# A change to a kernel

A Trainium2 kernel in raw Bass. Each change is traced through the code before it is run; then its result is given, and at the end why.

## The inputs

From the reference program:

~~~python
kernel_name = 'mk_adj_resnorm_d2_adj_r2_2f5a1f'
_drawn_inputs = setup_inputs
def setup_inputs(seed: int=0):
    np.random.seed(seed)
    _w = jnp.asarray
    def _rec_inputs():
        import jax
        import jax.numpy as jnp
        _gk = jax.random.key(seed)
        x = -9.806e-05 + 1 * jax.random.normal(jax.random.fold_in(_gk, 1), (4096, 64), jnp.float32)
        _a = jax.random.bernoulli(jax.random.fold_in(_gk, 2), 0.000488281, (4096, 4096))
        _a = jnp.logical_or(_a, jnp.swapaxes(_a, -1, -2))
        _a = jnp.logical_or(_a, jnp.eye(4096, dtype=bool))
        adj = _a.astype(jnp.int32)
        return (x, adj)
    x, adj = _rec_inputs()
    def _L0_gnn_setup():
        import jax, jax.numpy as jnp
        import numpy as np
        N = 4096
        D = 64
        NEG_INF = -9000000000000000.0
        LEAKY_SLOPE = 0.01
        key = jax.random.key(seed)
        k1, k2, k3 = jax.random.split(key, 3)
        h = jax.random.normal(k1, (N, D), dtype=jnp.float32)
        adj = jax.random.randint(k2, (N, N), 0, 2, dtype=jnp.int32)
        bound = float(np.sqrt(6.0 / (2 * D + 1)))
        a = jax.random.uniform(k3, (2 * D, 1), dtype=jnp.float32, minval=-bound, maxval=bound)
        return {'h': h, 'adj': adj, 'a': a}
    _L0_gnn_all = _L0_gnn_setup()
    _L0_gnn_in = {k: v for k, v in _L0_gnn_all.items() if k in ('a',)}
    del _L0_gnn_all
    def _L1_gnn_setup():
        import jax, jax.numpy as jnp
        import numpy as np
        ALPHA = 0.2
        NEG_INF = -9000000000000000.0
        key = jax.random.key(seed)
        k1, k2, k3, k4 = jax.random.split(key, 4)
        N, F_IN, F_OUT = (512, 64, 64)
        h = jax.random.normal(k1, (N, F_IN), dtype=jnp.float32)
        adj = jax.random.randint(k2, (N, N), 0, 2, dtype=jnp.int32)
        lim_W = 1.414 * np.sqrt(6.0 / (F_IN + F_OUT))
        W = jax.random.uniform(k3, (F_IN, F_OUT), minval=-lim_W, maxval=lim_W, dtype=jnp.float32)
        lim_a = 1.414 * np.sqrt(6.0 / (2 * F_OUT + 1))
        a = jax.random.uniform(k4, (2 * F_OUT, 1), minval=-lim_a, maxval=lim_a, dtype=jnp.float32)
        return {'h': h, 'adj': adj, 'W': W, 'a': a}
    _L1_gnn_all = _L1_gnn_setup()
    _L1_gnn_in = {k: v for k, v in _L1_gnn_all.items() if k in ('W', 'a')}
    del _L1_gnn_all
    return {'x': x, 'adj': adj, 'L0_gnn_a': _L0_gnn_in['a'], 'L1_gnn_W': _L1_gnn_in['W'], 'L1_gnn_a': _L1_gnn_in['a']}
def setup_inputs(seed=0):
    import zlib
    import numpy as np
    out = dict(_drawn_inputs(seed))
    spreads = {}
    factors = {}
    for name, (base, spread) in spreads.items():
        noise = np.random.default_rng([zlib.crc32(name.encode()), seed]).standard_normal(out[name].shape)
        drawn = base * np.exp(spread * noise) if base else spread * noise
        out[name] = jnp.asarray(drawn.astype(out[name].dtype))
    for name, factor in factors.items():
        out[name] = (out[name] * factor).astype(out[name].dtype)
    return out
~~~

## The kernel

This version passes the check below. Parts that the changes do not touch are left out, as marked.

~~~python
from contextlib import ExitStack
import concourse.bass as bass
from concourse import mybir
P = 128
N = 4096
F = 64
NQ = 8
TI = 4
KB = 8
NB = 4
ROWS = TI * P
HALF = N // 2
VCOLS = 1792
FD = F + 1
SPLIT = 3
WC = SPLIT * FD
SR = 4
MR = 2
SLOPE = (0.01, 0.2)
EPS = 1e-5
NO_EDGE = 0x30
EPI = (13, 17)
EARLY = 6 * NB
WEIGH_V, WEIGH_A = 6, 4
ALU = mybir.AluOpType
ACT = mybir.ActivationFunctionType
AX = mybir.AxisListType
# ... lines 28 to 30 left out
I32 = mybir.dt.int32
U32 = mybir.dt.uint32
U16 = mybir.dt.uint16
U8 = mybir.dt.uint8
I8 = mybir.dt.int8
def fast_attention(nc, x, adj, a0, w1, a1, x1_dram, out):
    with ExitStack() as ctx:
        def sb(name, shape, dt):
            return ctx.enter_context(nc.sbuf_tensor(name, shape, dt))
        def ps(name, shape, dt):
            return ctx.enter_context(nc.psum_tensor(name, shape, dt))
        def sem(name):
            return ctx.enter_context(nc.semaphore(name))
        mask_t = sb("mask_t", [P, NQ, KB, TI, P], U32)
        stage = sb("stage", [P, 2 * HALF + 2 * HALF // NB], U32)
        neg = sb("neg", [P, SR, ROWS, NB], I8)
        pos = sb("pos", [P, MR, ROWS, NB], I8)
        wmov = sb("wmov", [P, KB * NB, 2 * WC], BF16)
# ... lines 49 to 54 left out
        ident = sb("ident", [P, P], F32)
# ... lines 56 to 73 left out
        mv = sb("mv", [P, TI, 2], F32)
        def spare(q, half):
            flat = mask_t[:, q, :, :, :].rearrange("p k t i -> p (k t i)").bitcast(F32)
            return flat[:, half * NQ * TI * F:(half + 1) * NQ * TI * F].rearrange("p (t d) -> p t d", d=F)
        x_all, s_prod, d_prod = spare(NQ - 1, 0), spare(NQ - 1, 1), spare(NQ - 2, 0)
        acc = [ps(f"acc{t}", [P, 512], F32) for t in range(TI)]
        tb = ps("tb", [P, 4, P], F32)
        pg = ps("pg", [P, 512], F32)
        srcb = ps("srcb", [P, 2, 512], F32)
        x_landed = sem("x_landed")
        val_landed = sem("val_landed")
        w_landed = sem("w_landed")
        adj_landed = [sem(f"adj_landed{i}") for i in range(2)]
# ... lines 87 to 102 left out
        turned = sem("turned")
        masked = sem("masked")
# ... lines 105 to 127 left out
        mm_done = sem("mm_done")
# ... lines 129 to 132 left out
        bn_part = sem("bn_part")
        bn_done = sem("bn_done")
        elu_exp = sem("elu_exp")
        adj_v = adj.rearrange("(q t p) (h j) -> q t h p j", t=TI, p=P, h=2)
        x_v = x.rearrange("(q t p) d -> q p t d", t=TI, p=P)
        x1_v = x1_dram.rearrange("(q t p) d -> q p t d", t=TI, p=P)
        out_v = out.rearrange("(q t p) d -> q p t d", t=TI, p=P)
        adj_in = stage[:, 0:2 * HALF].bitcast(I32).rearrange("p (s j) -> p s j", s=2)
        enc = stage[:, 2 * HALF:].bitcast(F32).rearrange("p (s w) -> p s w", s=2)
        enc8 = stage[:, 2 * HALF:].bitcast(U8).rearrange("p (s w) -> p s w", s=2)
        w_early = stage[:, 0:EARLY * WC].bitcast(BF16).rearrange("p (c w) -> p c w", w=2 * WC)
        neg16 = neg[:, :, :, :].rearrange("p r i b -> p r (i b)").bitcast(U16)
        pos16 = pos[:, :, :, :].rearrange("p r i b -> p r (i b)").bitcast(U16)
        neg8 = neg[:, :, :, :].bitcast(FP8)
        pos8 = pos[:, :, :, :].bitcast(FP8)
        part = scr[:, 0, :].rearrange("p (t s c) -> p t s c", t=TI, s=2)
        num = scr[:, 1, 0:TI * FD].rearrange("p (t c) -> p t c", t=TI)
        tmp = scr[:, 1, TI * FD:2 * TI * FD].rearrange("p (t c) -> p t c", t=TI)
        zero_row, den, rden, var, rstd, mhalf = (small[:, i, :] for i in range(6))
        def weighed(layer, c0, c1):
            return (w_early if layer == 1 and c1 <= EARLY else wmov)[:, c0:c1]
        def wide(col, c):
            return col.unsqueeze(2).broadcast_to([P, TI, c])
        def later(count):
            return not isinstance(count, int) or count > 0
        def apart(eng, count):
            if not isinstance(count, int):
                eng.nop(nofuse=True)
        def is_first(q):
            return isinstance(q, int) and q == 0
        def is_last(q):
            return isinstance(q, int) and q == NQ - 1
        def all_supertiles(eng, body):
            for layer in range(2):
                body(layer, 0)
                with eng.Fori(1, NQ - 1) as q:
                    body(layer, q)
                body(layer, NQ - 1)
        def prepares(layer, q):
            return layer == 0 and not is_last(q)
        def before(layer, q):
            if is_first(q):
                return None if layer == 0 else (0, NQ - 1, NQ - 1)
            return layer, q - 1, NQ * layer + q - 1
        block = ctx.enter_context(nc.Block())
        @block.sync
        def _(sp):
            sp.dma_start(x_all, x.rearrange("(t p) d -> p t d", p=P)).then_inc(x_landed, 16)
            sp.dma_start(att0[:, :, :], a0.rearrange("(s d) o -> o s d", s=2).partition_broadcast(P)
                         .rearrange("p o s d -> p (o s) d")).then_inc(w_landed, 16)
            def load_adj(q, k):
                if later(KB * q + k - 1):
                    sp.wait_ge(enc_vec, KB * q + k - 1)
                    sp.wait_ge(enc_pool, KB * q + k - 1)
                sp.dma_start(adj_in[:, k % 2, :], adj_v[q, k // 2, k % 2]).then_inc(adj_landed[k % 2], 16)
            load_adj(0, 0)
            for k in range(KB):
                sp.dma_start(val[:, NB * k:NB * (k + 1), 0:F], x.rearrange("(k p b) d -> k p b d", p=P, b=NB)[k])\
                    .then_inc(val_landed, 16)
            for half in range(2):
                sp.dma_start(att1[:, half:half + 1], a1[half * F:(half + 1) * F, :]).then_inc(w_landed, 16)
            sp.dma_start(wl1[:, 0:F], w1).then_inc(w_landed, 16)
            for k in range(1, KB):
                load_adj(0, k)
            def store(layer, q):
                sp.wait_ge(pdone[layer], EPI[layer] * (q + 1))
                sp.dma_start((x1_v if layer == 0 else out_v)[q], xout[:, :, :]).then_inc(stored, 16)
            def load_resid(layer, q):
                if layer == 1:
                    sp.wait_ge(stored, 16 * NQ)
                sp.dma_start(resid[:, :, :], (x_v if layer == 0 else x1_v)[q]).then_inc(res_landed, 16)
            def body(layer, q):
                if prepares(layer, q):
                    for k in range(KB):
                        load_adj(q + 1, k)
                if before(layer, q) is not None:
                    store(*before(layer, q)[0:2])
                load_resid(layer, q)
            all_supertiles(sp, body)
            store(1, NQ - 1)
            sp.wait_ge(stored, 16 * 2 * NQ)
        @block.gpsimd
        def _(pool):
            nc.gpsimd.memset(ident[:, :], 0.0).then_inc(ident_zero, 1)
            nc.gpsimd.memset(ones[:, :], 1.0).then_inc(ones_set, 1)
            nc.gpsimd.memset(mhalf, -0.5).then_inc(ones_set, 1)
            pool.wait_ge(ident_zero, 1)
            nc.gpsimd.affine_select(out=ident[:, :], in_=ident[:, :], compare_op=ALU.not_equal, fill=1.0,
                                    base=0, pattern=[[-1, P]], channel_multiplier=1).then_inc(ident_set, 1)
            nc.gpsimd.memset(val[:, :, F:FD], 1.0).then_inc(ones_col, 1)
            pool.wait_ge(ones_set, 2)
            def encode(q, k):
                pool.wait_ge(adj_landed[k % 2], 16 * (4 * q + k // 2 + 1))
                if later(KB * q + k - 1):
                    pool.wait_ge(turned, KB * q + k - 1)
                apart(pool, q)
                nc.gpsimd.tensor_scalar(enc8[:, k % 2, VCOLS:HALF], adj_in[:, k % 2, VCOLS:HALF], 0.0, float(NO_EDGE),
                                        ALU.is_gt, ALU.add).then_inc(enc_pool, 1)
            def epilogue_sums(layer, q, Q):
                done, base = pdone[layer], EPI[layer] * q
                numf, tmpf = num[:, :, 0:F], tmp[:, :, 0:F]
                pool.wait_ge(acc_free, TI * (Q + 1))
                pool.wait_ge(a_set, 2 * (layer + 1))
                nc.gpsimd.tensor_tensor(num, part[:, :, 0, :], wide(acol[:, layer, 0, q, :], FD), ALU.mult)\
                    .then_inc(done, 1)
                nc.gpsimd.tensor_tensor(tmp, part[:, :, 1, :], wide(acol[:, layer, 1, q, :], FD), ALU.mult)\
                    .then_inc(done, 1)
                pool.wait_ge(done, base + 2)
                nc.gpsimd.tensor_tensor(num, num, tmp, ALU.add).then_inc(done, 1)
            def epilogue_empty_rows(layer, q, Q):
                done, base = pdone[layer], EPI[layer] * q
                numf, tmpf = num[:, :, 0:F], tmp[:, :, 0:F]
                pool.wait_ge(done, base + 3)
                apart(pool, q)
                nc.gpsimd.tensor_scalar(zero_row, num[:, :, F], 0.0, None, ALU.is_equal).then_inc(done, 1)
                pool.wait_ge(done, base + 4)
                nc.gpsimd.tensor_tensor(den, num[:, :, F], zero_row, ALU.add).then_inc(done, 1)
                pool.wait_ge(mean_set, layer + 1)
                nc.gpsimd.tensor_tensor(tmpf, wide(zero_row, F), meanv[:, :].unsqueeze(1)
                                        .broadcast_to([P, TI, F]), ALU.mult).then_inc(done, 1)
                pool.wait_ge(done, base + 6)
                nc.gpsimd.tensor_tensor(numf, numf, tmpf, ALU.add).then_inc(done, 1)
            def epilogue_divide(layer, q, Q):
                done, base = pdone[layer], EPI[layer] * q
                numf, tmpf = num[:, :, 0:F], tmp[:, :, 0:F]
# ... lines 258 to 261 left out
                if layer == 1:
# ... lines 263 to 265 left out
                    apart(pool, q)
                    nc.gpsimd.tensor_scalar(numf, numf, 0.0, None, ALU.max).then_inc(done, 1)
                    pool.wait_ge(elu_exp, q + 1)
                    apart(pool, q)
                    nc.gpsimd.tensor_scalar(tmpf, tmpf, -1.0, None, ALU.add).then_inc(done, 1)
                    pool.wait_ge(done, base + 11)
                    nc.gpsimd.tensor_tensor(numf, numf, tmpf, ALU.add).then_inc(done, 1)
                    pool.wait_ge(done, base + 12)
                pool.wait_ge(res_landed, 16 * (Q + 1))
                nc.gpsimd.tensor_tensor(numf, numf, resid[:, :, :], ALU.add).then_inc(done, 1)
            def epilogue_norm(layer, q, Q):
                done, end = pdone[layer], EPI[layer] * (q + 1)
                numf = num[:, :, 0:F]
                pool.wait_ge(bn_done, TI * (Q + 1))
                apart(pool, q)
                nc.gpsimd.tensor_scalar(var, mv[:, :, 1], EPS, None, ALU.add).then_inc(done, 1)
                pool.wait_ge(done, end - 3)
                nc.gpsimd.tensor_tensor(rstd, var, mhalf, ALU.pow).then_inc(done, 1)
                nc.gpsimd.tensor_tensor(numf, numf, wide(mv[:, :, 0], F), ALU.subtract).then_inc(done, 1)
                pool.wait_ge(done, end - 1)
                if later(Q):
# ... lines 287 to 289 left out
                elif later(q):
                    pool.wait_ge(rows_turned, q)
                nc.gpsimd.tensor_tensor(xout[:, :, :], numf, wide(rstd, F), ALU.mult).then_inc(done, 1)
            for k in range(KB):
                encode(0, k)
            def body(layer, q):
                prep, done = prepares(layer, q), before(layer, q)
                stages = {2: epilogue_sums, 3: epilogue_empty_rows, 4: epilogue_divide, 6: epilogue_norm}
                for k in range(KB):
                    if prep:
                        encode(q + 1, k)
                    if done is not None and k in stages:
                        stages[k](*done)
            all_supertiles(pool, body)
# ... lines 304 to 308 left out
        def _(act):
            act.wait_ge(wt_turned, 1)
            nc.scalar.copy(wl1[:, F:2 * F], pg[0:F, 0:F]).then_inc(wt_copied, 1)
            def exps_of_d(layer, c0, c1, n):
                act.wait_ge(dcen_set, n + 1)
                nc.scalar.activation(bcol[:, 0, c0:c1], dcen[:, c0:c1], ACT.Exp).then_inc(b_set, 1)
                nc.scalar.activation(bcol[:, 1, c0:c1], dcen[:, c0:c1], ACT.Exp, scale=SLOPE[layer])\
                    .then_inc(b_set, 1)
            def exps_of_s(layer):
                act.wait_ge(scen_set, 2 * (layer + 1))
                for side, scale in ((0, 1 - SLOPE[layer]), (1, SLOPE[layer] - 1)):
                    nc.scalar.activation(acol[:, layer, side, :, :].rearrange("p q t -> p (q t)"),
                                         scen[:, side, :], ACT.Exp, scale=scale).then_inc(a_set, 1)
            def round_parts(layer, g):
                w = weighed(layer, NB * g, NB * g + NB)
                for lot in range(2):
                    for side in range(2):
                        c = side * WC + lot * FD
                        act.wait_ge(w_vec, WEIGH_V * (NQ * layer + g) + 2 * lot + side + 1)
                        nc.scalar.copy(w[:, :, c:c + FD], prod[:, side, :, :]).then_inc(w_act, 1)
            def copy_turned(g):
                act.wait_ge(rows_turned, g + 1)
                if later(g):
                    act.wait_ge(projected, g)
                nc.scalar.copy(xt[:, :], pg[0:F, :]).then_inc(xt_set, 1)
            def elu(q):
                act.wait_ge(pdone[1], EPI[1] * q + 9)
                nc.scalar.activation(tmp[:, :, 0:F], tmp[:, :, 0:F], ACT.Exp).then_inc(elu_exp, 1)
            def body(layer, q):
                Q = NQ * layer + q
                done = before(layer, q)
                for k in range(KB):
                    if layer == 0 and is_first(q):
                        round_parts(0, k)
                    u = KB * Q + k
                    if k == 0:
                        act.wait_ge(spread, Q + 1)
                    if later(u - SR + 1):
                        act.wait_ge(mm_done, u - SR + 1)
                    apart(act, q)
                    for b in range(NB):
                        c = NB * k + b
                        if layer == 1 and is_first(q) and k == KB - 1 and b == 0:
                            copy_turned(NQ - 1)
                            exps_of_d(1, EARLY + NB, EARLY + 2 * NB, 3)
                            round_parts(1, 7)
                        ins = nc.scalar.activation(neg[:, k % SR, :, b], srcb[:, q % 2, :], ACT.Sign,
                                                   bias=dcol[:, layer, c:c + 1])
                    ins.then_inc(signs, 1)
                    if layer == 0 and done is not None and k == KB - 1:
                        copy_turned(done[1])
                    if layer == 0 and is_last(q):
                        if k == 1:
                            exps_of_d(1, 0, EARLY, 1)
                        if k >= 2:
                            round_parts(1, k - 2)
                    if layer == 1 and is_first(q):
                        if k == 0:
                            exps_of_d(1, EARLY, EARLY + NB, 2)
                        if k == 1:
                            round_parts(1, 6)
                    if done is not None and done[0] == 1 and k == 5:
                        elu(done[1])
                if layer == 1 and is_first(q):
                    exps_of_s(1)
# ... lines 374 to 378 left out
        def _(dve):
            def encode(q, k):
                dve.wait_ge(adj_landed[k % 2], 16 * (4 * q + k // 2 + 1))
                if later(KB * q + k - 1):
                    dve.wait_ge(turned, KB * q + k - 1)
                apart(dve, q)
                nc.vector.tensor_scalar(enc8[:, k % 2, 0:VCOLS], adj_in[:, k % 2, 0:VCOLS], 0.0, float(NO_EDGE),
                                        ALU.is_gt, ALU.add).then_inc(enc_vec, 1)
            def extract(q, k):
                dve.wait_ge(turned, KB * q + k + 1)
                apart(dve, q)
                half = 4 * (k % 2)
                nc.vector.tensor_scalar(mask_t[:, q, half:half + 4, k // 2, :], tb[:, :, :].bitcast(U32),
                                        0x01010101, 6, ALU.bitwise_and, ALU.logical_shift_left).then_inc(masked, 1)
            def over_rows(a):
                return a.unsqueeze(1).broadcast_to([P, NQ * TI, F])
            def find_max(layer, chunks):
                nc.vector.tensor_reduce(stat[:, 0:1], dcol[:, layer, 0:chunks], AX.X, ALU.max).then_inc(stat_set, 1)
            def spread_max(layer):
                dve.wait_ge(stat_turned, layer + 1)
                nc.vector.tensor_reduce(gst[0:1, 0:1], pg[0:1, 0:P], AX.X, ALU.max).then_inc(gst_set, 1)
            def centre(layer, c0, c1):
                dve.wait_ge(cmax_set, layer + 1)
                nc.vector.tensor_scalar(dcen[:, c0:c1], dcol[:, layer, c0:c1], cmax[:, layer, 0:1], None,
                                        ALU.subtract).then_inc(dcen_set, 1)
            def take_max(layer):
                dve.wait_ge(max_spread, layer + 1)
                nc.vector.tensor_copy(cmax[:, layer, 0:1], pg[:, P:P + 1]).then_inc(cmax_set, 1)
            def clip_s(layer):
                flat = scol[:, layer, :, :].rearrange("p q t -> p (q t)")
                nc.vector.tensor_scalar(scen[:, 0, :], flat, cmax[:, layer, 0:1], 0.0, ALU.add, ALU.min)\
                    .then_inc(scen_set, 1)
                nc.vector.tensor_scalar(scen[:, 1, :], flat, cmax[:, layer, 0:1], 0.0, ALU.add, ALU.max)\
                    .then_inc(scen_set, 1)
            def set_scur(Q, layer, q):
                if later(Q):
                    dve.wait_ge(spread, Q)
                nc.vector.tensor_copy(scur[:, :], scol[:, layer, q, :]).then_inc(scur_set, 1)
            def weigh(layer, g):
                n = NQ * layer + g
                cs = slice(NB * g, NB * g + NB)
                w = weighed(layer, NB * g, NB * g + NB)
                for side in range(2):
                    if later(n):
                        dve.wait_ge(w_vec, WEIGH_V * n)
                    nc.vector.tensor_tensor(prod[:, side, :, :], val[:, cs, :], bcol[:, side, cs].unsqueeze(2)
                                            .broadcast_to([P, NB, FD]), ALU.mult).then_inc(w_vec, 1)
                for side in range(2):
                    dve.wait_ge(w_act, WEIGH_A * n + side + 1)
                    nc.vector.tensor_tensor(prod[:, side, :, :], prod[:, side, :, :],
                                            w[:, :, side * WC:side * WC + FD], ALU.subtract).then_inc(w_vec, 1)
                for side in range(2):
                    c = side * WC + FD
                    dve.wait_ge(w_act, WEIGH_A * n + 2 + side + 1)
                    nc.vector.tensor_tensor(w[:, :, c + FD:c + 2 * FD], prod[:, side, :, :], w[:, :, c:c + FD],
                                            ALU.subtract).then_inc(w_vec, 1)
            def negative(layer, q, k):
                u = KB * (NQ * layer + q) + k
                bits = mask_t[:, q, k, :, :].rearrange("p t i -> p (t i)").bitcast(U16)
                dve.wait_ge(signs, u + 1)
                if layer == 0 and k == 0:
                    dve.wait_ge(masked, KB * (q + 1))
                nc.vector.tensor_tensor(neg16[:, k % SR, :], neg16[:, k % SR, :], bits, ALU.bitwise_and)\
                    .then_inc(negs, 1)
            def positive(layer, q, k):
                u = KB * (NQ * layer + q) + k
                bits = mask_t[:, q, k, :, :].rearrange("p t i -> p (t i)").bitcast(U16)
                if later(u - MR + 1):
                    dve.wait_ge(mm_done, u - MR + 1)
                dve.wait_ge(negs, u + 1)
                nc.vector.tensor_tensor(pos16[:, k % MR, :], neg16[:, k % SR, :], bits, ALU.bitwise_xor)\
                    .then_inc(poss, 1)
            def sum_parts(layer, q, Q):
                if layer == 1 and is_first(q):
                    dve.wait_ge(pdone[0], EPI[0] * NQ)
                elif later(q):
                    dve.wait_ge(pdone[layer], EPI[layer] * q)
                for t in range(TI):
                    if t < TI - 1:
                        dve.wait_ge(acc_ready, (TI - 1) * Q + t + 1)
                    else:
                        dve.wait_ge(mm_done, KB * (Q + 1))
                    nc.vector.tensor_reduce(
                        part[:, t, :, :],
                        acc[t][:, 0:2 * WC].rearrange("p (s r c) -> p s c r", s=2, r=SPLIT),
                        AX.X, ALU.add).then_inc(acc_free, 1)
            def take_reciprocal(layer, q):
                dve.wait_ge(pdone[layer], EPI[layer] * q + 5)
                nc.vector.reciprocal(rden, den).then_inc(recips, 1)
            def take_stats(layer, q, Q):
                dve.wait_ge(pdone[layer], EPI[layer] * (q + 1) - 4)
                for t in range(TI):
                    nc.vector.bn_stats(bst[:, t, :], num[:, t, 0:F]).then_inc(bn_part, 1)
                dve.wait_ge(bn_part, TI * (Q + 1))
                apart(dve, q)
                for t in range(TI):
                    nc.vector.bn_aggr(mv[:, t, :], bst[:, t, :]).then_inc(bn_done, 1)
            def group_values(g):
                dve.wait_ge(projected, g + 1)
                v = pg[:, 0:NB * FD].rearrange("p (b c) -> p b c", c=FD)
                vv = val[:, :, :].rearrange("p (g b) c -> p g b c", b=NB)
                dd = dcol[:, 1, :].rearrange("p (g b) -> p g b", b=NB)
                nc.vector.tensor_copy(vv[:, g, :, 0:F], v[:, :, 0:F]).then_inc(grp_set, 1)
                nc.vector.tensor_copy(dd[:, g, :], v[:, :, F]).then_inc(grp_set, 1)
                nc.vector.tensor_copy(scol[:, 1, g, :], pg[:, NB * FD:NB * FD + TI]).then_inc(grp_set, 1)
            def sum_values():
                nc.vector.tensor_reduce(meanv[:, :], val[:, :, 0:F].rearrange("p c f -> p f c"), AX.X, ALU.add)\
                    .then_inc(mean_sum, 1)
            def take_mean(layer):
                dve.wait_ge(mean_ps, layer + 1)
                nc.vector.tensor_scalar(meanv[:, :], pg[:, 0:F], 1.0 / N, None, ALU.mult).then_inc(mean_set, 1)
            dve.wait_ge(w_landed, 16 * 4)
            dve.wait_ge(x_landed, 16)
# ... lines 492 to 502 left out
            set_scur(0, 0, 0)
            dve.wait_ge(d_set, 1)
            find_max(0, KB * NB)
            extract(0, 0)
            nc.vector.tensor_copy(proj[:, 0:F], wl1[:, 0:F]).then_inc(proj_set, 1)
            dve.wait_ge(wa_ready, 1)
            nc.vector.tensor_copy(proj[:, F:F + 1], pg[0:F, F + 1:F + 2]).then_inc(proj_set, 1)
            nc.vector.tensor_copy(proj[:, F + 1:F + 2], pg[0:F, F:F + 1]).then_inc(proj_set, 1)
            encode(0, 2)
            spread_max(0)
            extract(0, 1)
            take_max(0)
            centre(0, 0, KB * NB)
            clip_s(0)
            for k in range(2, KB):
                if k < KB - 1:
                    encode(0, k + 1)
                extract(0, k)
            dve.wait_ge(b_set, 2)
            def body(layer, q):
                Q = NQ * layer + q
                prep, done = prepares(layer, q), before(layer, q)
                for k in range(KB):
                    if layer == 0 and is_first(q):
                        weigh(0, k)
                    if prep and k == 0:
                        encode(q + 1, 0)
                    if layer == 1 and is_first(q) and k == KB - 1:
                        group_values(NQ - 1)
                        dve.wait_ge(grp_set, 3 * NQ)
                        centre(1, EARLY + NB, EARLY + 2 * NB)
                        clip_s(1)
                        dve.wait_ge(b_set, 8)
                        weigh(1, 7)
# ... lines 537 to 539 left out
                        if k == (5 if done[0] == 0 else 7):
                            take_stats(*done)
                    negative(layer, q, k)
                    if prep and k < KB - 1:
                        encode(q + 1, k + 1)
                    positive(layer, q, k)
                    if done is not None and k == 0:
                        sum_parts(*done)
                    if prep:
                        extract(q + 1, k)
                    if done is not None:
                        if layer == 0 and k == 7:
                            group_values(done[1])
# ... lines 553 to 562 left out
                    if layer == 0 and is_last(q):
                        if k == 0:
                            dve.wait_ge(grp_set, 3 * (NQ - 2))
                            find_max(1, EARLY)
                        if k == 1:
                            spread_max(1)
                            take_max(1)
                            centre(1, 0, EARLY)
                            dve.wait_ge(b_set, 4)
                            dve.wait_ge(turned, KB * NQ)
                        if 2 <= k:
                            weigh(1, k - 2)
                    if layer == 1 and is_first(q):
                        if k == 0:
                            dve.wait_ge(grp_set, 3 * (NQ - 1))
                            centre(1, EARLY, EARLY + NB)
                        if k == 1:
                            dve.wait_ge(b_set, 6)
                            weigh(1, 6)
# ... lines 582 to 590 left out
        def _(pe):
            pe.wait_ge(ident_set, 1)
            pe.wait_ge(w_landed, 16 * 4)
            nc.tensor.transpose(pg[0:F, 0:F], wl1[:, 0:F], ident[0:F, 0:F]).then_inc(wt_turned, 1)
            pe.wait_ge(wt_copied, 1)
            nc.tensor.matmul(pg[0:F, F:F + 2], wl1[:, F:2 * F], att1[:, :], start=True, stop=True)\
                .then_inc(wa_ready, 1)
            def turn_masks(q, k):
                n = KB * q + k
                pe.wait_ge(enc_vec, n + 1)
                pe.wait_ge(enc_pool, n + 1)
                if later(n):
                    pe.wait_ge(masked, n)
                for j in range(4):
                    ins = nc.tensor.transpose(tb[:, j, :], enc[:, k % 2, j * P:(j + 1) * P], ident[:, :])
                ins.then_inc(turned, 1)
            def spread_rows(Q, bank):
                pe.wait_ge(scur_set, Q + 1)
                if later(Q - 1):
                    pe.wait_ge(signs, KB * (Q - 1))
                for t in range(TI):
                    ins = nc.tensor.matmul(srcb[:, bank, t * P:(t + 1) * P], scur[:, t:t + 1].broadcast_to([P, P]),
                                           ident[:, :], start=True, stop=True)
                ins.then_inc(spread, 1)
            def turn_stat(layer):
                pe.wait_ge(stat_set, layer + 1)
                nc.tensor.transpose(pg[0:1, 0:P], stat[:, 0:1], ident[:, :]).then_inc(stat_turned, 1)
            def spread_stat(layer):
                pe.wait_ge(gst_set, layer + 1)
                nc.tensor.matmul(pg[:, P:P + 1], ones[0:1, :], gst[0:1, 0:1], start=True, stop=True)\
                    .then_inc(max_spread, 1)
            def turn_group(g):
                pe.wait_ge(pdone[0], EPI[0] * (g + 1))
                pe.wait_ge(mean_set, 1)
                if later(g):
                    pe.wait_ge(grp_set, 3 * g)
                if is_last(g):
                    pe.wait_ge(cmax_set, 2)
                apart(pe, g)
                for t in range(TI):
                    ins = nc.tensor.transpose(pg[0:F, t * P:(t + 1) * P], xout[:, t, :], ident[:, :])
                ins.then_inc(rows_turned, 1)
            def project_group(g):
                pe.wait_ge(xt_set, g + 1)
                pe.wait_ge(proj_set, 3)
                for b in range(NB):
                    nc.tensor.matmul(pg[:, b * FD:(b + 1) * FD], xt[:, b:ROWS:NB], proj[:, 0:FD],
                                     start=True, stop=True)
                for t in range(TI):
                    c = NB * FD + t
                    ins = nc.tensor.matmul(pg[:, c:c + 1], xt[:, t * P:(t + 1) * P], proj[:, FD:FD + 1],
                                           start=True, stop=True)
                ins.then_inc(projected, 1)
            def products(layer, q, k):
                Q = NQ * layer + q
# ... lines 646 to 651 left out
                for t in range(TI):
                    if k == 0 and later(Q):
                        pe.wait_ge(acc_free, TI * (Q - 1) + t + 1)
                        apart(pe, q)
                    for b in range(NB):
                        c = NB * k + b
                        w = weighed(layer, c, c + 1)
                        for side, m in enumerate((pos8[:, k % MR], neg8[:, k % SR])):
                            first = k == 0 and b == 0 and side == 0
                            last = k == KB - 1 and b == NB - 1 and side == 1
                            ins = nc.tensor.matmul(
                                acc[t][:, side * WC:(side + 1) * WC], m[:, t * P:(t + 1) * P, b],
                                w[:, 0, side * WC:(side + 1) * WC], start=first, stop=last, skip_group_check=True)
                    if k == KB - 1 and t < TI - 1:
                        ins.then_inc(acc_ready, 1)
                ins.then_inc(mm_done, 1)
            def spread_mean(layer):
                pe.wait_ge(mean_sum, layer + 1)
                if layer == 0:
                    pe.wait_ge(cmax_set, 1)
                else:
                    pe.wait_ge(grp_set, 3 * NQ)
                nc.tensor.matmul(pg[:, 0:F], ones[:, :], meanv[:, :], start=True, stop=True).then_inc(mean_ps, 1)
            pe.wait_ge(ones_set, 2)
            turn_masks(0, 0)
            spread_rows(0, 0)
            pe.wait_ge(proj_set, 3)
            turn_stat(0)
            turn_masks(0, 1)
            spread_stat(0)
            for k in range(2, KB):
                turn_masks(0, k)
            def body(layer, q):
                Q = NQ * layer + q
                prep, done = prepares(layer, q), before(layer, q)
                for k in range(KB):
                    if prep:
                        turn_masks(q + 1, k)
                    if layer == 0 and done is not None:
                        if k == 6:
                            turn_group(done[1])
                        if k == 7:
                            project_group(done[1])
                    if layer == 0 and is_first(q) and k == 6:
                        spread_mean(0)
                    if layer == 0 and is_last(q) and k == 1:
                        pe.wait_ge(grp_set, 3 * (NQ - 2))
                        turn_stat(1)
                        spread_stat(1)
                    if layer == 1 and is_first(q):
                        if k == 5:
                            turn_group(NQ - 1)
                        if k == 6:
                            project_group(NQ - 1)
                    if k == 3:
                        if not is_last(q):
                            spread_rows(Q + 1, (q + 1) % 2)
                        elif layer == 0:
                            spread_rows(NQ, 0)
                    products(layer, q, k)
                if layer == 1 and is_first(q):
                    spread_mean(1)
            all_supertiles(pe, body)
def program(nc, x, adj, a0, w1, a1, x1_dram, out):
    fast_attention(nc, x, adj, a0, w1, a1, x1_dram, out)
def kernel(x, adj, L0_gnn_a, L1_gnn_W, L1_gnn_a):
# ... lines 718 to 723 left out
    for name, a in (("x", x), ("adj", adj), ("a0", L0_gnn_a), ("w1", L1_gnn_W), ("a1", L1_gnn_a)):
        a = _np.ascontiguousarray(a)
        arrays[f"in_{name}"] = a
        args.append(nc.dram_tensor(f"in_{name}", a.shape, _mybir.dt.from_np(a.dtype), kind="ExternalInput").ap())
    args.append(nc.dram_tensor("x1_rows", (N, F), F32, kind="Internal").ap())
    args.append(nc.dram_tensor("out_0", (N, F), F32, kind="ExternalOutput").ap())
# ... lines 730 to 733 left out
~~~

## The check

Each version is built for the chip and then run in the instruction-level simulator with its race detector on. The run must end, and the outputs must be finite and agree with the reference within bounds. A version can fail by a data race, a semaphore race, a deadlock, NaN or inf, wrong values, a read of memory that it has not written, or a refusal by the build. The simulator fills memory that was never written with NaN and refuses most reads of bytes that still belong to an earlier tile.

## Change 1, to the kernel above

~~~diff
--- before.py
+++ after.py
@@ -10,7 +10,7 @@
 NB = 4
 ROWS = TI * P
 HALF = N // 2
-VCOLS = 1792
+VCOLS = 1664
 FD = F + 1
 SPLIT = 3
 WC = SPLIT * FD
@@ -20,7 +20,7 @@
 EPS = 1e-5
 NO_EDGE = 0x30
 EPI = (13, 17)
-EARLY = 6 * NB
+EARLY = 6
 WEIGH_V, WEIGH_A = 6, 4
 ALU = mybir.AluOpType
 ACT = mybir.ActivationFunctionType
@@ -42,7 +42,8 @@
         def sem(name):
             return ctx.enter_context(nc.semaphore(name))
         mask_t = sb("mask_t", [P, NQ, KB, TI, P], U32)
-        stage = sb("stage", [P, 2 * HALF + 2 * HALF // NB], U32)
+        adj_in = sb("adj_in", [P, 2, HALF], I32)
+        enc = sb("enc", [P, 2, HALF // NB], F32)
         neg = sb("neg", [P, SR, ROWS, NB], I8)
         pos = sb("pos", [P, MR, ROWS, NB], I8)
         wmov = sb("wmov", [P, KB * NB, 2 * WC], BF16)
@@ -137,10 +138,7 @@
         x_v = x.rearrange("(q t p) d -> q p t d", t=TI, p=P)
         x1_v = x1_dram.rearrange("(q t p) d -> q p t d", t=TI, p=P)
         out_v = out.rearrange("(q t p) d -> q p t d", t=TI, p=P)
-        adj_in = stage[:, 0:2 * HALF].bitcast(I32).rearrange("p (s j) -> p s j", s=2)
-        enc = stage[:, 2 * HALF:].bitcast(F32).rearrange("p (s w) -> p s w", s=2)
-        enc8 = stage[:, 2 * HALF:].bitcast(U8).rearrange("p (s w) -> p s w", s=2)
-        w_early = stage[:, 0:EARLY * WC].bitcast(BF16).rearrange("p (c w) -> p c w", w=2 * WC)
+        enc8 = enc[:, :, :].bitcast(U8)
         neg16 = neg[:, :, :, :].rearrange("p r i b -> p r (i b)").bitcast(U16)
         pos16 = pos[:, :, :, :].rearrange("p r i b -> p r (i b)").bitcast(U16)
         neg8 = neg[:, :, :, :].bitcast(FP8)
@@ -149,8 +147,6 @@
         num = scr[:, 1, 0:TI * FD].rearrange("p (t c) -> p t c", t=TI)
         tmp = scr[:, 1, TI * FD:2 * TI * FD].rearrange("p (t c) -> p t c", t=TI)
         zero_row, den, rden, var, rstd, mhalf = (small[:, i, :] for i in range(6))
-        def weighed(layer, c0, c1):
-            return (w_early if layer == 1 and c1 <= EARLY else wmov)[:, c0:c1]
         def wide(col, c):
             return col.unsqueeze(2).broadcast_to([P, TI, c])
         def later(count):
@@ -168,8 +164,10 @@
                 with eng.Fori(1, NQ - 1) as q:
                     body(layer, q)
                 body(layer, NQ - 1)
-        def prepares(layer, q):
-            return layer == 0 and not is_last(q)
+        def ahead(layer, q, k, steps):
+            if layer == 1 or is_last(q) and k + steps >= KB:
+                return None
+            return q + (k + steps) // KB, (k + steps) % KB
         def before(layer, q):
             if is_first(q):
                 return None if layer == 0 else (0, NQ - 1, NQ - 1)
@@ -192,8 +190,7 @@
             for half in range(2):
                 sp.dma_start(att1[:, half:half + 1], a1[half * F:(half + 1) * F, :]).then_inc(w_landed, 16)
             sp.dma_start(wl1[:, 0:F], w1).then_inc(w_landed, 16)
-            for k in range(1, KB):
-                load_adj(0, k)
+            load_adj(0, 1)
             def store(layer, q):
                 sp.wait_ge(pdone[layer], EPI[layer] * (q + 1))
                 sp.dma_start((x1_v if layer == 0 else out_v)[q], xout[:, :, :]).then_inc(stored, 16)
@@ -202,12 +199,13 @@
                     sp.wait_ge(stored, 16 * NQ)
                 sp.dma_start(resid[:, :, :], (x_v if layer == 0 else x1_v)[q]).then_inc(res_landed, 16)
             def body(layer, q):
-                if prepares(layer, q):
-                    for k in range(KB):
-                        load_adj(q + 1, k)
-                if before(layer, q) is not None:
-                    store(*before(layer, q)[0:2])
-                load_resid(layer, q)
+                for k in range(KB):
+                    if ahead(layer, q, k, 2):
+                        load_adj(*ahead(layer, q, k, 2))
+                    if k == 5:
+                        if before(layer, q) is not None:
+                            store(*before(layer, q)[0:2])
+                        load_resid(layer, q)
             all_supertiles(sp, body)
             store(1, NQ - 1)
             sp.wait_ge(stored, 16 * 2 * NQ)
@@ -290,14 +288,14 @@
                 elif later(q):
                     pool.wait_ge(rows_turned, q)
                 nc.gpsimd.tensor_tensor(xout[:, :, :], numf, wide(rstd, F), ALU.mult).then_inc(done, 1)
-            for k in range(KB):
-                encode(0, k)
+            encode(0, 0)
+            encode(0, 1)
             def body(layer, q):
-                prep, done = prepares(layer, q), before(layer, q)
-                stages = {2: epilogue_sums, 3: epilogue_empty_rows, 4: epilogue_divide, 6: epilogue_norm}
+                done = before(layer, q)
+                stages = {0: epilogue_sums, 1: epilogue_empty_rows, 2: epilogue_divide, 4: epilogue_norm}
                 for k in range(KB):
-                    if prep:
-                        encode(q + 1, k)
+                    if ahead(layer, q, k, 2):
+                        encode(*ahead(layer, q, k, 2))
                     if done is not None and k in stages:
                         stages[k](*done)
             all_supertiles(pool, body)
@@ -320,7 +318,7 @@
                     nc.scalar.activation(acol[:, layer, side, :, :].rearrange("p q t -> p (q t)"),
                                          scen[:, side, :], ACT.Exp, scale=scale).then_inc(a_set, 1)
             def round_parts(layer, g):
-                w = weighed(layer, NB * g, NB * g + NB)
+                w = wmov[:, NB * g:NB * g + NB]
                 for lot in range(2):
                     for side in range(2):
                         c = side * WC + lot * FD
@@ -350,7 +348,7 @@
                         c = NB * k + b
                         if layer == 1 and is_first(q) and k == KB - 1 and b == 0:
                             copy_turned(NQ - 1)
-                            exps_of_d(1, EARLY + NB, EARLY + 2 * NB, 3)
+                            exps_of_d(1, NB * (EARLY + 1), NB * KB, 3)
                             round_parts(1, 7)
                         ins = nc.scalar.activation(neg[:, k % SR, :, b], srcb[:, q % 2, :], ACT.Sign,
                                                    bias=dcol[:, layer, c:c + 1])
@@ -359,14 +357,14 @@
                         copy_turned(done[1])
                     if layer == 0 and is_last(q):
                         if k == 1:
-                            exps_of_d(1, 0, EARLY, 1)
-                        if k >= 2:
-                            round_parts(1, k - 2)
+                            exps_of_d(1, 0, NB * EARLY, 1)
+                        if k >= 3:
+                            round_parts(1, k - 3)
                     if layer == 1 and is_first(q):
                         if k == 0:
-                            exps_of_d(1, EARLY, EARLY + NB, 2)
-                        if k == 1:
-                            round_parts(1, 6)
+                            exps_of_d(1, NB * EARLY, NB * (EARLY + 1), 2)
+                        if k < 2:
+                            round_parts(1, k + 5)
                     if done is not None and done[0] == 1 and k == 5:
                         elu(done[1])
                 if layer == 1 and is_first(q):
@@ -417,7 +415,9 @@
             def weigh(layer, g):
                 n = NQ * layer + g
                 cs = slice(NB * g, NB * g + NB)
-                w = weighed(layer, NB * g, NB * g + NB)
+                w = wmov[:, NB * g:NB * g + NB]
+                if layer == 1:
+                    dve.wait_ge(mm_done, KB * (NQ - 1) + g + 1)
                 for side in range(2):
                     if later(n):
                         dve.wait_ge(w_vec, WEIGH_V * n)
@@ -436,8 +436,8 @@
                 u = KB * (NQ * layer + q) + k
                 bits = mask_t[:, q, k, :, :].rearrange("p t i -> p (t i)").bitcast(U16)
                 dve.wait_ge(signs, u + 1)
-                if layer == 0 and k == 0:
-                    dve.wait_ge(masked, KB * (q + 1))
+                if layer == 0:
+                    dve.wait_ge(masked, u + 1)
                 nc.vector.tensor_tensor(neg16[:, k % SR, :], neg16[:, k % SR, :], bits, ALU.bitwise_and)\
                     .then_inc(negs, 1)
             def positive(layer, q, k):
@@ -504,33 +504,25 @@
             dve.wait_ge(d_set, 1)
             find_max(0, KB * NB)
             extract(0, 0)
+            spread_max(0)
+            take_max(0)
+            centre(0, 0, KB * NB)
+            clip_s(0)
             nc.vector.tensor_copy(proj[:, 0:F], wl1[:, 0:F]).then_inc(proj_set, 1)
             dve.wait_ge(wa_ready, 1)
             nc.vector.tensor_copy(proj[:, F:F + 1], pg[0:F, F + 1:F + 2]).then_inc(proj_set, 1)
             nc.vector.tensor_copy(proj[:, F + 1:F + 2], pg[0:F, F:F + 1]).then_inc(proj_set, 1)
-            encode(0, 2)
-            spread_max(0)
-            extract(0, 1)
-            take_max(0)
-            centre(0, 0, KB * NB)
-            clip_s(0)
-            for k in range(2, KB):
-                if k < KB - 1:
-                    encode(0, k + 1)
-                extract(0, k)
             dve.wait_ge(b_set, 2)
             def body(layer, q):
                 Q = NQ * layer + q
-                prep, done = prepares(layer, q), before(layer, q)
+                done = before(layer, q)
                 for k in range(KB):
                     if layer == 0 and is_first(q):
                         weigh(0, k)
-                    if prep and k == 0:
-                        encode(q + 1, 0)
                     if layer == 1 and is_first(q) and k == KB - 1:
                         group_values(NQ - 1)
                         dve.wait_ge(grp_set, 3 * NQ)
-                        centre(1, EARLY + NB, EARLY + 2 * NB)
+                        centre(1, NB * (EARLY + 1), NB * KB)
                         clip_s(1)
                         dve.wait_ge(b_set, 8)
                         weigh(1, 7)
@@ -540,13 +532,13 @@
                         if k == (5 if done[0] == 0 else 7):
                             take_stats(*done)
                     negative(layer, q, k)
-                    if prep and k < KB - 1:
-                        encode(q + 1, k + 1)
+                    if ahead(layer, q, k, 2):
+                        encode(*ahead(layer, q, k, 2))
                     positive(layer, q, k)
                     if done is not None and k == 0:
                         sum_parts(*done)
-                    if prep:
-                        extract(q + 1, k)
+                    if ahead(layer, q, k, 1):
+                        extract(*ahead(layer, q, k, 1))
                     if done is not None:
                         if layer == 0 and k == 7:
                             group_values(done[1])
@@ -563,19 +555,19 @@
                     if layer == 0 and is_last(q):
                         if k == 0:
                             dve.wait_ge(grp_set, 3 * (NQ - 2))
-                            find_max(1, EARLY)
+                            find_max(1, NB * EARLY)
                         if k == 1:
                             spread_max(1)
                             take_max(1)
-                            centre(1, 0, EARLY)
+                            centre(1, 0, NB * EARLY)
                             dve.wait_ge(b_set, 4)
-                            dve.wait_ge(turned, KB * NQ)
-                        if 2 <= k:
-                            weigh(1, k - 2)
+                        if k >= 3:
+                            weigh(1, k - 3)
                     if layer == 1 and is_first(q):
                         if k == 0:
                             dve.wait_ge(grp_set, 3 * (NQ - 1))
-                            centre(1, EARLY, EARLY + NB)
+                            centre(1, NB * EARLY, NB * (EARLY + 1))
+                            weigh(1, 5)
                         if k == 1:
                             dve.wait_ge(b_set, 6)
                             weigh(1, 6)
@@ -655,13 +647,12 @@
                         apart(pe, q)
                     for b in range(NB):
                         c = NB * k + b
-                        w = weighed(layer, c, c + 1)
                         for side, m in enumerate((pos8[:, k % MR], neg8[:, k % SR])):
                             first = k == 0 and b == 0 and side == 0
                             last = k == KB - 1 and b == NB - 1 and side == 1
                             ins = nc.tensor.matmul(
                                 acc[t][:, side * WC:(side + 1) * WC], m[:, t * P:(t + 1) * P, b],
-                                w[:, 0, side * WC:(side + 1) * WC], start=first, stop=last, skip_group_check=True)
+                                wmov[:, c, side * WC:(side + 1) * WC], start=first, stop=last, skip_group_check=True)
                     if k == KB - 1 and t < TI - 1:
                         ins.then_inc(acc_ready, 1)
                 ins.then_inc(mm_done, 1)
@@ -677,16 +668,13 @@
             spread_rows(0, 0)
             pe.wait_ge(proj_set, 3)
             turn_stat(0)
-            turn_masks(0, 1)
             spread_stat(0)
-            for k in range(2, KB):
-                turn_masks(0, k)
             def body(layer, q):
                 Q = NQ * layer + q
-                prep, done = prepares(layer, q), before(layer, q)
+                done = before(layer, q)
                 for k in range(KB):
-                    if prep:
-                        turn_masks(q + 1, k)
+                    if ahead(layer, q, k, 1):
+                        turn_masks(*ahead(layer, q, k, 1))
                     if layer == 0 and done is not None:
                         if k == 6:
                             turn_group(done[1])
~~~

### Trace

1. Hunks in order.
- `VCOLS` goes from 1792 to 1664, which moves the DVE/Pool split of `enc8`. `EARLY` becomes 6 groups.
- `stage` is split into `adj_in` and `enc`. `w_early` and `weighed` go, so layer 1 weights land in `wmov`.
- `prepares` is replaced by `ahead(layer, q, k, steps)`.
- SP: two preamble loads, then loads two steps ahead. `store`/`load_resid` sit at k == 5.
- Pool: two preamble encodes, and epilogue stages at k = 0, 1, 2, 4.
- ACT: `exps_of_d` ranges are rescaled, and `round_parts(1, ..)` comes a step later.
- DVE: `weigh(1, g)` gains a wait on `mm_done`, and `negative` waits `masked` u + 1. The preamble is reordered: `spread_max`, `take_max`, `centre`, `clip_s` now precede the three `proj` copies. `encode` runs two ahead and `extract` one ahead.
- PE: `turn_masks` for (0, 1) to (0, 7) leave the preamble, and `products` reads `wmov`.

2. Does SBUF grow? `stage` held 2·2048 + 1024 = 5120 words. `adj_in` holds 4096 words and `enc` 1024. The sum is equal. `enc[:, :, :].bitcast(U8)` gives [P, 2, 2048], the shape `enc8` had.

3. Does the new split leave enc bytes uncovered? DVE writes 0:1664 and Pool writes 1664:2048 through `VCOLS:HALF`. Together they cover the slot.

4. Can `weigh(1, g)` overwrite weights that layer 0 still reads? It waits `mm_done` for 56 + g + 1, the completion of `products(0, 7, g)`. ACT's `round_parts` waits on `w_vec` increments that follow that wait. At k = 3, g = 0 needs 57, and at k = 7, g = 4 needs 61. Both products lie earlier on PE. The write-after-read question closes on `dve.wait_ge(mm_done, KB * (NQ - 1) + g + 1)`.

5. Do the rescaled chunk ranges agree? `NB * EARLY` = 24, then 24:28 and 28:32, on ACT and DVE alike. Group 5 is weighed at layer 1 k = 0, on ACT through `round_parts(1, k + 5)` and on DVE through `weigh(1, 5)`. The order 0..4, 5, 6, 7 keeps `WEIGH_V * n` in step.

6. Does the adjacency ring keep order? Loads run (0,0), (0,1), then (0,2) at body k = 0, and so on. `load_adj` waits for encodes 0..n-2, and `encode` of n waits `turned` n - 1. Slot n % 2 is therefore free in both buffers. In the last supertile `ahead` stops at k = 6 for two steps and at k = 7 for one.

7. Can Pool's earlier epilogue block an encode that DVE needs? At k = 4 Pool issues `encode(q, 6)` and then waits `bn_done`, which `take_stats` feeds at DVE k = 5. DVE's k = 4 needs `extract(q, 5)`, hence Pool's `encode(q, 5)` from k = 3, already past. For `epilogue_divide` at k = 2 the position of `take_reciprocal` is in omitted lines, so that part stays undecided.

8. SP at k = 5 waits for `pdone` of the previous supertile. `load_adj(q, 7)` precedes it in the same step, so DVE's `encode(q, 7)` at k = 5 has its data. The residual for Q is loaded in body Q and used in body Q + 1. The order holds.

9. Which extracts feed `negative(0, 0, 0)`? It reads `mask_t[:, q, k, :, :]`, all four t of key block 0. `extract` writes `mask_t[:, q, half:half + 4, k // 2, :]` with `half = 4 * (k % 2)`. Extract 0 fills blocks 0..3 for t = 0 only, and t = 1, 2, 3 come from extracts 2, 4, 6. The old wait was `masked` ≥ 8. The new `masked` ≥ u + 1 is 1 for u = 0. At that point in the DVE program only `extract(0, 0)` has been issued, so t = 1..3 of q = 0 would be unwritten. `spare` covers only q = 6 and 7, so no earlier bytes are there. That is a read of never-written memory, provided the program reaches it.

10. Does the program reach it? The DVE preamble, printed, in new order:
- `find_max(0, KB * NB)` raises `stat_set` to 1.
- `extract(0, 0)` waits `turned` 1 and raises `masked` to 1.
- `spread_max(0)` waits `dve.wait_ge(stat_turned, layer + 1)`, that is 1.
- `take_max(0)`, `centre` and `clip_s` follow.
- Only then come the three copies into `proj`, each `.then_inc(proj_set, 1)`.

11. The PE preamble, in order:
- the `wt_turned` transpose and the `wa_ready` matmul.
- `turn_masks(0, 0)`, raising `turned` to 1.
- `spread_rows(0, 0)`, after `scur_set` 1.
- `pe.wait_ge(proj_set, 3)`, unchanged.
- `turn_stat(0)`, the first instruction that raises `stat_turned`.
- `spread_stat(0)`.

12. Values at the meeting point: DVE stands at `stat_turned` ≥ 1 with `stat_turned` = 0 and `proj_set` = 0. PE stands at `proj_set` ≥ 3. `stat_turned` is raised by `turn_stat`, behind PE's wait. `proj_set` is raised by three printed copies, behind DVE's wait. In the old order the copies preceded `spread_max(0)`, and PE could pass.

13. Could an omitted line break the cycle? The count of 3 equals the three printed increments, and each column of `proj` is written by them. The wait protects `pg` columns 64 and 65, which `turn_stat` overwrites through `pg[0:1, 0:P]`, so an additional increment elsewhere would defeat its purpose. Neither ACT nor Pool has a printed increment of either semaphore. The two engines sit in a closed cycle.

14. Do the others run on past it? ACT needs `dcen_set` 1 for its first exponentials, which `centre` raises after the stuck point. Pool finishes encodes 0 and 1 and then waits for more adjacency. SP's next load depends on those encodes, and later ones on `turned`. None reaches a store of the result. The reduction in step 9 lies in the DVE body, behind the blocked preamble, so it is not met.

15. Weighing: two faults are found. The unwritten mask read would be certain if DVE entered its body. The preamble cycle between `stat_turned` and `proj_set` comes earlier, does not depend on schedule, and prevents that entry. The expected result is a deadlock before the first supertile begins.

Verdict before the run: it deadlocks (chance of passing: 2 in 100).

### Result

The version deadlocked.

~~~text
DeadlockException: Deadlock detected!
simulate(): machine quiescent with 30 timeline(s) still parked — deadlock:
  core 0 I-1206: parked on SemWait { wait: SyncWait { sync_type: semaphore, id: 130, ant_name: Some("stat_turned"), wait_mode: sem_ge_imm, wait_value: Some(1), wait_reg: None }, receive_overhead_ns: 7 }
  core 0 I-2331: parked on SemWait { wait: SyncWait { sync_type: semaphore, id: 114, ant_name: Some("proj_set"), wait_mode: sem_ge_imm, wait_value: Some(3), wait_reg: None }, receive_overhead_ns: 12 }
  core 0 I-267: parked on SemWait { wait: SyncWait { sync_type: semaphore, id: 121, ant_name: Some("turned"), wait_mode: sem_ge_imm, wait_value: Some(2), wait_reg: None }, receive_overhead_ns: 35 }
[cut]
~~~

## Trying a fix

Steps 10 to 12: I-1206 is DVE at `stat_turned` 1, I-2331 PE at `proj_set` 3; I-267 waits `turned` 2. The message is cut. The copies must precede `spread_max(0)`. Step 9 also holds: each load must bring one key block for all four row tiles.

~~~diff
--- before.py
+++ after.py
@@ -135,5 +135,5 @@
         bn_done = sem("bn_done")
         elu_exp = sem("elu_exp")
-        adj_v = adj.rearrange("(q t p) (h j) -> q t h p j", t=TI, p=P, h=2)
+        adj_v = adj.rearrange("(q t p) (k j) -> q k p t j", t=TI, p=P, k=KB)
         x_v = x.rearrange("(q t p) d -> q p t d", t=TI, p=P)
         x1_v = x1_dram.rearrange("(q t p) d -> q p t d", t=TI, p=P)
@@ -183,5 +183,6 @@
                     sp.wait_ge(enc_vec, KB * q + k - 1)
                     sp.wait_ge(enc_pool, KB * q + k - 1)
-                sp.dma_start(adj_in[:, k % 2, :], adj_v[q, k // 2, k % 2]).then_inc(adj_landed[k % 2], 16)
+                sp.dma_start(adj_in[:, k % 2, :].rearrange("p (t j) -> p t j", t=TI), adj_v[q, k])\
+                    .then_inc(adj_landed[k % 2], 16)
             load_adj(0, 0)
             for k in range(KB):
@@ -386,6 +387,5 @@
                 dve.wait_ge(turned, KB * q + k + 1)
                 apart(dve, q)
-                half = 4 * (k % 2)
-                nc.vector.tensor_scalar(mask_t[:, q, half:half + 4, k // 2, :], tb[:, :, :].bitcast(U32),
+                nc.vector.tensor_scalar(mask_t[:, q, k, :, :], tb[:, :, :].bitcast(U32),
                                         0x01010101, 6, ALU.bitwise_and, ALU.logical_shift_left).then_inc(masked, 1)
             def over_rows(a):
@@ -505,12 +505,12 @@
             find_max(0, KB * NB)
             extract(0, 0)
+            nc.vector.tensor_copy(proj[:, 0:F], wl1[:, 0:F]).then_inc(proj_set, 1)
+            dve.wait_ge(wa_ready, 1)
+            nc.vector.tensor_copy(proj[:, F:F + 1], pg[0:F, F + 1:F + 2]).then_inc(proj_set, 1)
+            nc.vector.tensor_copy(proj[:, F + 1:F + 2], pg[0:F, F:F + 1]).then_inc(proj_set, 1)
             spread_max(0)
             take_max(0)
             centre(0, 0, KB * NB)
             clip_s(0)
-            nc.vector.tensor_copy(proj[:, 0:F], wl1[:, 0:F]).then_inc(proj_set, 1)
-            dve.wait_ge(wa_ready, 1)
-            nc.vector.tensor_copy(proj[:, F:F + 1], pg[0:F, F + 1:F + 2]).then_inc(proj_set, 1)
-            nc.vector.tensor_copy(proj[:, F + 1:F + 2], pg[0:F, F:F + 1]).then_inc(proj_set, 1)
             dve.wait_ge(b_set, 2)
             def body(layer, q):
~~~

The copies need only `wa_ready`, so `proj_set` reaches 3 and PE passes. Each load now holds four runs of 512 columns; its transposes give `mask_t[:, q, k, :, :]`, exactly what `masked` u + 1 promises. Key order stays block * 512 + 4p + b, and all counts and sizes stay. The main risk is the left-out position of `take_reciprocal`: Pool waits for it at k = 2, before `encode(q, 5)`. If it likely stands at the head of DVE's k = 4 or earlier, it is reached. Chance of passing: 84 in 100.

The patched version passed the check.

The run confirms that the patched version ends and passes; it was not run on a chip. Both faults are cured with the short lead kept; neither cure was tested alone. "each load must bring one key block" is too strong: extracting a supertile ahead would also serve, but gives up that lead. "The copies need only `wa_ready`" omits `wl1`, covered by `dve.wait_ge(w_landed, 16 * 4)`. The place of `take_reciprocal` was a guess.

## Why change 1 failed

The deciding point is program order: an increment may not stand behind a wait that needs it through another engine. Before the change the copies preceded `spread_max(0)`, so PE's wait could be met. No timing is involved, so a chip would hang too (not run); the Trainium skill's page "Debugging Trainium Hangs" lists unsatisfiable semaphore waits as a cause.

For the second fault, a count may release to a reader only bytes that the counted instructions, or work ordered before them, wrote. `masked` of 8 protected the old layout.

The trace in hindsight. The forecast was right, by the real cause: steps 10 to 12 decided it.

Step 14 is false in "Pool finishes encodes 0 and 1 and then waits for more adjacency". `load_adj(0, 2)` needs encode counts of 1 and `load_adj(0, 3)` counts of 2. Pool's `encode(0, 2)` needs `turned` 1, already met. Pool likely parks in `encode(0, 3)` on `turned` 2, as I-267 suggests. SP stops for good at `load_adj(0, 4)`, which needs 3 of each encode count: DVE's `encode(0, 2)`, in the body behind the blocked preamble, never runs.

Step 1 is too broad in "`round_parts(1, ..)` comes a step later": that holds for groups 0 to 5, while groups 6 and 7 keep their places.

Step 13 argued about left-out lines by inference; the message confirms that `proj_set` stayed below 3. Step 7's doubt about `take_reciprocal` is closed by the run of the patched version, which keeps the same epilogue stages and ends.

Step 9's second fault was never met in a run. The patched version lacks it: `adj_v` now carries all four t per k, and `extract` fills `mask_t[:, q, k, :, :]`, so `masked` u + 1 suffices.

To carry over. When a preamble is reordered on one engine, list each moved wait with the instruction that raises its semaphore, and check that the raiser's engine does not first wait, directly or through other engines, for an increment that the move put behind that wait.
